# A change to a kernel

A Trainium2 kernel in raw Bass. Each change is traced through the code before it is run; then its result is given, and at the end why.

## The inputs

The reference program's inputs, by name, type and shape:

~~~text
L0_attn_x: float32 [2, 4096, 256]
L0_attn_W_el: float32 [256, 24]
L0_attn_b_el: float32 [24]
L0_attn_W_le: float32 [24, 256]
L0_attn_b_le: float32 [256]
L0_ffn_w1: float32 [256, 1024]
L0_ffn_b1: float32 [1024]
L0_ffn_w2: float32 [1024, 256]
L0_ffn_b2: float32 [256]
~~~

## The kernel

This version passes the check below. Parts that the changes do not touch are left out, as marked.

~~~python
import math
import struct
from contextlib import ExitStack
import concourse.bass as bass
from concourse import mybir
F32, F32R, BF16, U32 = mybir.dt.float32, mybir.dt.float32r, mybir.dt.bfloat16, mybir.dt.uint32
ALU = mybir.AluOpType
ACT = mybir.ActivationFunctionType
AX = mybir.AxisListType
P = 128
TOKENS, E, HID, LAT, SYN = 2 * 4096, 256, 1024, 24, 12
TILES = TOKENS // P
CT = 4
CTOK = CT * P
CHUNKS = TILES // CT
KB = E // P
MB = HID // P
HF = E // 2
HR = 4
BANK = 512
W1_PARTS = ((0, 2), (2, 4), (4, 6), (6, MB))
W1_LOADS = ((0, 2), (2, 4), (4, MB))
W2_PARTS = ((0, 2), (2, 4), (4, MB))
W2_LOADS = ((0, 4), (4, MB))
SCALES = (2, 4, 8, 16, 32)
NS = len(SCALES)
PREFIX = [s * s for s in SCALES]
FR = max(PREFIX) // E
FRE = FR * E // P
LN_EPS = 1e-5
SEG = 32
IDLE = 12
HALF = CT // 2
GTOK = HALF * P
HEAD = 1
GROUPS = 3
ROWS = GROUPS * SEG
LOOK = 4
LAST_PIECES = ((0, slice(0, CTOK)), (1, slice(0, GTOK)), (1, slice(GTOK, CTOK)))
SINE = [(-1.0) ** n / math.factorial(2 * n + 1) for n in range(8)]
PAIRS = len(SINE) // 2
COLS = 2 * KB
TOP_WORD = float(struct.unpack("<I", struct.pack("<f", 25.0))[0])
K_MASK = 0
K_CLOG = K_MASK + NS * FRE
K_NUM = K_CLOG + NS * FRE
K_INVN = K_NUM + FRE
K_C1 = K_INVN + NS
K_C2 = K_C1 + COLS
K_ODD = K_C2 + COLS
K_EVEN = K_ODD + PAIRS * COLS
K_WK = K_EVEN + PAIRS * COLS
K_END = K_WK + COLS
S_B1 = 0
S_BLE = S_B1 + MB
S_B2 = S_BLE + KB
S_WEL = S_B2 + KB
S_END = S_WEL + KB * LAT
def build(nc, x, xt, small, latent, w1, w2, ident, consts, basis, codes, out):
    ctx = ExitStack()
    with ctx:
        def sb(name, shape, dt):
            return ctx.enter_context(nc.sbuf_tensor(name, shape, dt))
        def ps(name, shape, dt):
            return ctx.enter_context(nc.psum_tensor(name, shape, dt))
        def sem(name):
            return ctx.enter_context(nc.semaphore(name))
        xt_sb = sb("xt_sb", [P, CHUNKS, KB, CTOK], F32)
        x_sb = [sb(f"x_sb{i}", [P, CT, E], F32) for i in range(2)]
        rows_sb = [sb(f"rows_sb{i}", [P, 2, CTOK], F32) for i in range(2)]
        xn0 = rows_sb[1][:, :, :].rearrange("p a (j e) -> p (a j) e", e=E)
        xc0 = rows_sb[0]
        xn = sb("xn", [P, KB, CTOK], F32)
        uv = sb("uv", [P, KB, CTOK], F32)
        xT_hi = [sb(f"xT_hi{i}", [P, KB, CTOK], F32R) for i in range(2)]
        xT_lo = [sb(f"xT_lo{i}", [P, KB, CTOK], F32R) for i in range(2)]
        uv_hi = sb("uv_hi", [P, KB, CTOK], F32R)
        uv_lo = sb("uv_lo", [P, KB, CTOK], F32R)
        h = [sb(f"h{i}", [P, CTOK], F32) for i in range(2)]
        h_hi = [sb(f"h_hi{i}", [P, CTOK], F32R) for i in range(HR)]
        h_lo = [sb(f"h_lo{i}", [P, CTOK], F32R) for i in range(HR)]
        late = xt_sb[:, CHUNKS - 4:CHUNKS, :, :].rearrange("p c k t -> p (c k t)")
        w1_f = late[:, 0:KB * HID]
        w2_f = late[:, KB * HID:KB * HID + MB * E].rearrange("p (m e) -> p m e", m=MB)
        w1_hi = sb("w1_hi", [P, KB, HID], F32R)
        w1_lo = sb("w1_lo", [P, KB, HID], F32R)
        w2_hi = sb("w2_hi", [P, MB, E], F32R)
        w2_lo = sb("w2_lo", [P, MB, E], F32R)
        small_sb = sb("small_sb", [P, S_END], F32)
        latent_sb = sb("latent_sb", [LAT, 1 + E], F32)
# ... lines 91 to 95 left out
        wel_t = sb("wel_t", [P, 2, KB, LAT], F32)
        basis_sb = sb("basis_sb", [P, KB, HF], F32)
        basis_w = sb("basis_w", [P, KB, HF], F32)
        c_f = sb("c_f", [P, 2, HF], F32)
        c_hi = sb("c_hi", [P, 2, HF], F32R)
        c_lo = sb("c_lo", [P, 2, HF], F32R)
        cw = sb("cw", [P, KB, P], F32R)
        stats = sb("stats", [P, CT, 6], F32)
# ... lines 104 to 123 left out
        filt_w = sb("filt_w", [P, KB], F32)
        word = sb("word", [P, CTOK], BF16)
        rest = sb("rest", [LAT, CTOK], F32)
        cor = sb("cor", [ROWS, CTOK], BF16)
        le_t = sb("le_t", [LAT, 2, HF], F32)
        le_r1 = sb("le_r1", [LAT, 2, HF], F32)
        le_mid = sb("le_mid", [LAT, 2, HF], BF16)
        le3 = sb("le3", [ROWS, 2, HF], BF16)
        p_h = ps("p_h", [P, 2, BANK], F32)
        p_f = ps("p_f", [P, 2, BANK], F32)
        p_s = ps("p_s", [P, 2, BANK], F32)
        p_l = ps("p_l", [P, BANK], F32)
# ... lines 136 to 164 left out
        up_done = sem("up_done")
        gelu_done, h_hi_done, h_lo_done = sem("gelu_done"), sem("h_hi_done"), sem("h_lo_done")
        down_done = sem("down_done")
        lat_done, wave_done = sem("lat_done"), sem("wave_done")
        rest_done, bits_done, checked = sem("rest_done"), sem("bits_done"), sem("checked")
        syn_done, cor_done, le_done = sem("syn_done"), sem("cor_done"), sem("le_done")
        ffn_added, sums_added, summed = sem("ffn_added"), sem("sums_added"), sem("summed")
        tail_down, tail_out = sem("tail_down"), sem("tail_out")
        link, pool_link = sem("link"), sem("pool_link")
        x_rows = x.rearrange("b s e -> (b s) e").rearrange("(p t) e -> p (t e)", p=P)
        rows_dram = nc.dram_tensor("rows_dram", (2, 2, P * CT), F32, kind="Internal").ap()
        CW = CT * E
        def nth(c, par):
            return 8 * (c + par)
        def all_to(c, par):
            return 8 * (c - par) + 16
        def half_tokens(part, g):
            return part[:, :, g * GTOK:(g + 1) * GTOK]
        def half_bank(g):
            return p_s[:, g, :].rearrange("p (k t) -> p k t", k=KB)
        def part_of(loads, m0):
            return [n for n, (a, b) in enumerate(loads) if a <= m0 < b][0]
        def w1_taken(n):
            m0, m1 = W1_PARTS[n]
            a, b = W1_LOADS[part_of(W1_LOADS, m0)]
            piece = w1_f[:, a * KB * P:b * KB * P].rearrange("p (k h) -> p k h", k=KB)
            return piece[:, :, (m0 - a) * P:(m1 - a) * P]
        last_out = out[(CHUNKS - 1) * P:CHUNKS * P, :].rearrange("p (k t) -> p k t", k=KB)
        block = ctx.enter_context(nc.Block())
        @block.sync
        def _(sp):
            x0 = x_sb[0][:, :, :].rearrange("p j e -> p (j e)")
            for cols, arrived in ((slice(0, E), x_first[0]), (slice(E, HALF * E), x_first[1]),
                                  (slice(HALF * E, CW), x_in[0])):
                sp.dma_start(x0[:, cols], x_rows[:, cols]).then_inc(arrived, 16)
            def load_w1(n):
                cols = slice(W1_LOADS[n][0] * KB * P, W1_LOADS[n][1] * KB * P)
                sp.dma_start(w1_f[:, cols], w1[:, cols]).then_inc(w1_in[n], 16)
            def load_w2(n):
                m0, m1 = W2_LOADS[n]
                sp.dma_start(w2_f[:, m0:m1, :].rearrange("p m e -> p (m e)"),
                             w2[:, m0 * E:m1 * E]).then_inc(w2_in[n], 16)
            def load_x(c):
                par = c % 2
                if c >= 2:
                    sp.wait_ge(stat_done, c)
                sp.dma_start(x_sb[par][:, :, :].rearrange("p j e -> p (j e)"),
                             x_rows[:, c * CW:(c + 1) * CW]).then_inc(x_in[par], 16)
            def load_xt(c):
                par = c % 2
                if c >= 2:
                    sp.wait_ge(xt_in[par], 8 * (c - par))
                if c == CHUNKS - 4:
                    sp.wait_ge(w1_ready, len(W1_PARTS))
                    sp.wait_ge(w2_ready, len(W2_PARTS))
                sp.dma_start(xt_sb[:, c, :, :].rearrange("p k t -> p (k t)"),
                             xt[c * P:(c + 1) * P, :]).then_inc(xt_in[par], 16)
            def spread_rows(c):
# ... lines 223 to 232 left out
                elif c == 2:
                    sp.wait_ge(turned, KB)
                else:
                    sp.wait_ge(t0_done, 2)
                sp.dma_start(rows_sb[par][:, :, :].rearrange("p a t -> p (a t)"),
# ... lines 238 to 268 left out
            for n in (0, 2):
                k, tok = LAST_PIECES[n]
                sp.wait_ge(tail_out, n + 1)
                sp.dma_start(last_out[:, k, tok], xt_sb[:, CHUNKS - 1, k, tok]).then_inc(stored, 16)
            sp.wait_ge(stored, 16 * (CHUNKS - 1 + len(LAST_PIECES)))
        @block.gpsimd
        def _(pool):
# ... lines 276 to 281 left out
            links = [0]
            def then(ins):
                links[0] += 1
                ins.then_inc(pool_link, 1)
                pool.wait_ge(pool_link, links[0])
            def inverse_root(step, par, tiles=slice(0, CT), mean=True):
                pool.wait_ge(stat_done, step + 1)
                nc.gpsimd.tensor_tensor(var_eps[:, tiles], mv[par][:, tiles, 1], eps[:, tiles],
                                        ALU.add).then_inc(veps_done, 1)
                if mean:
                    nc.gpsimd.tensor_copy(row_nums[par][:, 0, tiles], mv[par][:, tiles, 0]).then_inc(mean_done, 1)
                pool.wait_ge(veps_done, step + 1)
                nc.gpsimd.tensor_tensor(row_nums[par][:, 1, tiles], var_eps[:, tiles], minus_half[:, tiles],
                                        ALU.pow).then_inc(rstd_done, 1)
            def turn(c):
                pool.wait_ge(scaled, c)
                pool.wait_ge(u_lo, c)
                for k, op in enumerate((ALU.add, ALU.subtract)):
                    nc.gpsimd.tensor_tensor(uv[:, k, :], xn[:, 0, :], xn[:, 1, :], op).then_inc(turned, 1)
            for g in range(2):
                inverse_root(g, 0, slice(g * HALF, (g + 1) * HALF), mean=False)
            inverse_root(1 + HEAD, 1)
            pool.wait_ge(angle_made, 1)
# ... lines 305 to 332 left out
        def _(act):
            act.wait_ge(pool_set, 2)
            nc.scalar.activation(early[:], eps[:], ACT.Gelu)
            def columns_hi(c, par):
                act.wait_ge(scaled, c)
                nc.scalar.copy(xT_hi[par][:, :, :], xn[:, :, :]).then_inc(t_hi, 1)
            def turned_hi(c, first=False):
                act.wait_ge(turned, KB * (c + 1))
                if not first:
                    act.wait_ge(wave_done, c)
                nc.scalar.copy(uv_hi[:, :, :], uv[:, :, :]).then_inc(u_hi, 1)
            def latents_rest(c, first=False):
                act.wait_ge(lat_done, c + 1)
                if not first:
                    act.wait_ge(bits_done, c)
                nc.scalar.mul(rest[:], p_l[SEG:SEG + LAT, :], -1.0).then_inc(rest_done, 1)
            def gelu(c, m, first=False):
                act.wait_ge(up_done, MB * c + m + 1)
                if not (first and m < 2):
                    act.wait_ge(h_lo_done, MB * c + m - 1)
                nc.scalar.activation(h[m % 2][:], p_h[:, m % 2, :], ACT.Gelu,
                                     bias=small_sb[:, S_B1 + m:S_B1 + m + 1]).then_inc(gelu_done, 1)
            def hidden_hi(c, m, first=False):
                act.wait_ge(gelu_done, MB * c + m + 1)
                if not (first and m < HR):
                    act.wait_ge(down_done, MB * c + m + 1 - HR)
                nc.scalar.copy(h_hi[m % HR][:], h[m % 2][:]).then_inc(h_hi_done, 1)
            def chunk(c, par):
                for m in range(MB):
                    gelu(c, m)
                    hidden_hi(c, m)
                    if m == 0:
                        latents_rest(c)
                    if m == 1:
                        turned_hi(c)
                    if m == 4:
                        columns_hi(c + 1, 1 - par)
            def first_branch_chunk(c, par):
                for m in range(MB):
                    gelu(c, m)
                    hidden_hi(c, m)
                    if m == 0:
                        latents_rest(c - 1, first=True)
                    if m == 2:
                        latents_rest(c)
                        turned_hi(c)
                    if m == 4:
                        columns_hi(c + 1, 1 - par)
            def last_chunk(c):
                for m in range(MB):
                    gelu(c, m)
                    hidden_hi(c, m)
                    if m == 0:
                        latents_rest(c)
                    if m == 1:
                        turned_hi(c)
                k, tok = LAST_PIECES[1]
                act.wait_ge(tail_out, 2)
                act.dma_start(last_out[:, k, tok], xt_sb[:, CHUNKS - 1, k, tok]).then_inc(stored, 16)
            def w1_part_hi(n):
                cols = slice(W1_PARTS[n][0] * P, W1_PARTS[n][1] * P)
                act.wait_ge(w1_in[part_of(W1_LOADS, W1_PARTS[n][0])], 16)
                nc.scalar.copy(w1_hi[:, :, cols], w1_taken(n)).then_inc(w1_hi_ready, 1)
            def w2_part_hi(n):
                m0, m1 = W2_PARTS[n]
                act.wait_ge(w2_in[part_of(W2_LOADS, m0)], 16)
                nc.scalar.copy(w2_hi[:, m0:m1, :], w2_f[:, m0:m1, :]).then_inc(w2_hi_ready, 1)
            w1_part_hi(0)
            for g in range(2):
# ... lines 402 to 460 left out
        def _(dve):
# ... lines 462 to 465 left out
            links = [0]
            def then(ins):
                links[0] += 1
                ins.then_inc(link, 1)
                dve.wait_ge(link, links[0])
            def statistics(c, par):
                dve.wait_ge(x_in[par], all_to(c, par))
                for j in range(CT):
                    last = nc.vector.bn_stats(stats[:, j, :], x_sb[par][:, j, :])
                last.then_inc(stats_made, 1)
            def aggregate(par, tiles=range(CT)):
                for j in tiles:
                    last = nc.vector.bn_aggr(mv[par][:, j, :], stats[:, j, :])
                last.then_inc(stat_done, 1)
            def columns(c):
                return xt_sb[:, bass.ds(c, 1), :, :].rearrange("p c k t -> p (c k) t")
            def to_halves(numbers):
                return numbers.unsqueeze(1).broadcast_to([P, KB, CTOK])
            def centre(c, par):
                dve.wait_ge(xt_in[par], all_to(c, par))
                dve.wait_ge(rows_in[par], nth(c, par))
                if not (isinstance(c, int) and c == 1):
                    dve.wait_ge(turned, KB * c)
                    dve.wait_ge(t_hi, c - 1)
                nc.vector.tensor_tensor(xn[:, :, :], columns(c), to_halves(rows_sb[par][:, 0, :]),
                                        ALU.subtract).then_inc(centred, 1)
            def scale(c, par):
                dve.wait_ge(centred, c)
                nc.vector.tensor_tensor(xn[:, :, :], xn[:, :, :], to_halves(rows_sb[par][:, 1, :]),
                                        ALU.mult).then_inc(scaled, 1)
            def columns_lo(c, par):
                dve.wait_ge(t_hi, c)
                nc.vector.tensor_tensor(xT_lo[par][:, :, :], xn[:, :, :], xT_hi[par][:, :, :].bitcast(F32),
                                        ALU.subtract).then_inc(t_lo, 1)
            def turned_lo(c):
                dve.wait_ge(u_hi, c + 1)
                nc.vector.tensor_tensor(uv_lo[:, :, :], uv[:, :, :], uv_hi[:, :, :].bitcast(F32),
                                        ALU.subtract).then_inc(u_lo, 1)
            def hidden_lo(c, m):
                dve.wait_ge(h_hi_done, MB * c + m + 1)
                nc.vector.tensor_tensor(h_lo[m % HR][:], h[m % 2][:], h_hi[m % HR][:].bitcast(F32),
                                        ALU.subtract).then_inc(h_lo_done, 1)
            def take_bits(c, par):
                dve.wait_ge(rest_done, c + 1)
                nc.vector.scalar_tensor_tensor(out=word[SEG * par:SEG * par + LAT, :], in0=p_l[0:LAT, :],
                                               scalar=latent_sb[:, 0:1], in1=rest[:],
                                               op0=ALU.add, op1=ALU.is_gt).then_inc(bits_done, 1)
            def correct(c, gone=1):
                dve.wait_ge(checked, c + 1 + gone)
                nc.vector.tensor_scalar(cor[:], p_g[0:ROWS, :].bitcast(U32), TOP_WORD, None,
                                        ALU.is_gt).then_inc(cor_done, 1)
            def take_checks(c):
                dve.wait_ge(checked, c + 1)
                nc.vector.tensor_scalar(word[3 * SEG:3 * SEG + SYN, :], p_g[3 * SEG:3 * SEG + SYN, :], 0.5, None,
                                        ALU.is_gt).then_inc(syn_done, 1)
            def add_ffn(c):
                dve.wait_ge(down_done, MB * (c + 1))
                for k in range(KB):
                    xc = columns(c)[:, k, :]
                    nc.vector.scalar_tensor_tensor(out=xc, in0=p_f[:, k, :], scalar=bias[:, k:k + 1], in1=xc,
                                                   op0=ALU.add, op1=ALU.add).then_inc(ffn_added, 1)
            def add_sums(c):
                dve.wait_ge(le_done, c + 1)
                dve.wait_ge(ffn_added, KB * (c + 1))
                for k in range(KB):
                    xc = columns(c)[:, k, :]
                    nc.vector.tensor_tensor(xc, p_s[:, 0, :], xc, ALU.add).then_inc(sums_added, 1)
            def add_differences(c):
                dve.wait_ge(sums_added, KB * (c + 1))
                for k, op in ((0, ALU.add), (1, ALU.subtract)):
                    xc = columns(c)[:, k, :]
                    nc.vector.tensor_tensor(xc, xc, p_s[:, 1, :], op).then_inc(summed, 1)
            def chunk(c, par):
                b = c - 1
                statistics(c + 1, 1 - par)
                add_ffn(b)
                dve.wait_ge(stats_made, c + HEAD + 2)
                hidden_lo(c, 0)
                aggregate(1 - par)
                take_bits(c, par)
                hidden_lo(c, 1)
                turned_lo(c)
                hidden_lo(c, 2)
                correct(b)
                take_checks(c)
                hidden_lo(c, 3)
                centre(c + 1, 1 - par)
                scale(c + 1, 1 - par)
                hidden_lo(c, 4)
                add_sums(b)
                columns_lo(c + 1, 1 - par)
                hidden_lo(c, 5)
                add_differences(b)
                hidden_lo(c, 6)
                hidden_lo(c, 7)
            def first_branch_chunk(c, par):
                b = c - 1
                statistics(c + 1, 1 - par)
                dve.wait_ge(stats_made, c + HEAD + 2)
                hidden_lo(c, 0)
                aggregate(1 - par)
                take_bits(b, 1 - par)
                add_ffn(b)
                hidden_lo(c, 1)
                hidden_lo(c, 2)
                turned_lo(c)
                take_checks(b)
                take_bits(c, par)
                hidden_lo(c, 3)
                centre(c + 1, 1 - par)
                scale(c + 1, 1 - par)
                hidden_lo(c, 4)
                correct(b)
                take_checks(c)
                columns_lo(c + 1, 1 - par)
                hidden_lo(c, 5)
                add_sums(b)
                hidden_lo(c, 6)
                add_differences(b)
                hidden_lo(c, 7)
            def last_chunk(c, par):
                b = c - 1
                add_ffn(b)
                hidden_lo(c, 0)
                take_bits(c, par)
                hidden_lo(c, 1)
                turned_lo(c)
                hidden_lo(c, 2)
                correct(b)
                take_checks(c)
                hidden_lo(c, 3)
                hidden_lo(c, 4)
                add_sums(b)
                add_differences(b)
                hidden_lo(c, 5)
                correct(c)
                hidden_lo(c, 6)
                dve.wait_ge(le_done, c + 1)
                for k in range(KB):
                    xc = xt_sb[:, c, k, :]
                    nc.vector.scalar_tensor_tensor(out=xc, in0=p_s[:, 0, :], scalar=bias[:, k:k + 1], in1=xc,
                                                   op0=ALU.add, op1=ALU.add).then_inc(sums_added, 1)
                hidden_lo(c, 7)
                add_differences(c)
                dve.wait_ge(summed, KB * (c + 1))
                for k, tok in LAST_PIECES:
                    dve.wait_ge(tail_down, k + 1)
                    xc = xt_sb[:, c, k, tok]
                    nc.vector.tensor_tensor(xc, p_f[:, k, tok], xc, ALU.add).then_inc(tail_out, 1)
            def w1_part_lo(n):
                cols = slice(W1_PARTS[n][0] * P, W1_PARTS[n][1] * P)
                dve.wait_ge(w1_hi_ready, n + 1)
                nc.vector.tensor_tensor(w1_lo[:, :, cols], w1_taken(n), w1_hi[:, :, cols].bitcast(F32),
                                        ALU.subtract).then_inc(w1_ready, 1)
            def w2_part_lo(n):
                m0, m1 = W2_PARTS[n]
                dve.wait_ge(w2_hi_ready, n + 1)
                nc.vector.tensor_tensor(w2_lo[:, m0:m1, :], w2_f[:, m0:m1, :], w2_hi[:, m0:m1, :].bitcast(F32),
                                        ALU.subtract).then_inc(w2_ready, 1)
            def normalise(g):
                dve.wait_ge(rstd_done, g + 1)
                for j in range(g * HALF, (g + 1) * HALF):
                    last = nc.vector.tensor_scalar(xn0[:, j, :], x_sb[0][:, j, :], mv[0][:, j, 0:1],
                                                   row_nums[0][:, 1, j:j + 1], ALU.subtract, ALU.mult)
                last.then_inc(xn0_done, 1)
            for j in range(HALF):
                dve.wait_ge(x_first[j], 16)
                last = nc.vector.bn_stats(stats[:, j, :], x_sb[0][:, j, :])
            last.then_inc(stats_made, 1)
            dve.wait_ge(stats_made, 1)
            aggregate(0, range(HALF))
            dve.wait_ge(x_in[0], 16)
            for j in range(HALF, CT):
                last = nc.vector.bn_stats(stats[:, j, :], x_sb[0][:, j, :])
            last.then_inc(stats_made, 1)
            dve.wait_ge(stats_made, 2)
            aggregate(0, range(HALF, CT))
            for g in range(2):
                normalise(g)
            w1_part_lo(0)
            for g in range(2):
                dve.wait_ge(t0_hi, g + 1)
                nc.vector.tensor_tensor(half_tokens(xT_lo[0], g), half_bank(g), half_tokens(xT_hi[0], g).bitcast(F32),
                                        ALU.subtract).then_inc(t0_lo, 1)
            table = [P, NS, FRE]
            masks = con[:, K_MASK:K_MASK + NS * FRE].rearrange("p (s f) -> p s f", f=FRE)
            logs = con[:, K_CLOG:K_CLOG + NS * FRE].rearrange("p (s f) -> p s f", f=FRE)
            numbers = con[:, K_NUM:K_NUM + FRE].unsqueeze(1).broadcast_to(table)
            values = fr_v[:, :].unsqueeze(1).broadcast_to(table)
            w1_part_lo(1)
            first_rows = p_s[:, :, :].rearrange("p g (a t) -> p (g a) t", t=P)[:, :, 0]
            nc.vector.tensor_copy(fr_v[:, :], first_rows).then_inc(fr_taken, 1)
            dve.wait_ge(fr_taken, 1)
            dve.wait_ge(con_in, 16)
            then(nc.vector.tensor_tensor(fr_a[:], values, masks, ALU.mult))
            nc.vector.tensor_reduce(fr_s[:, 0, :], fr_a[:], AX.X, ALU.add).then_inc(part_sums, 1)
            hidden_lo(0, 0)
            w2_part_lo(0)
            dve.wait_ge(fr_summed, 1)
            then(nc.vector.tensor_tensor(fr_s[:, 1, :], p_g[:, 0:NS], con[:, K_INVN:K_INVN + NS], ALU.mult))
            then(nc.vector.tensor_tensor(fr_b[:], values, fr_s[:, 1, :].unsqueeze(2).broadcast_to(table), ALU.is_gt))
            then(nc.vector.tensor_tensor(fr_a[:], fr_b[:], masks, ALU.mult))
            nc.vector.tensor_reduce(fr_s[:, 2, :], fr_a[:], AX.X, ALU.add).then_inc(part_counts, 1)
            w1_part_lo(2)
            hidden_lo(0, 1)
            statistics(1, 1)
            dve.wait_ge(stats_made, 3)
            aggregate(1)
            hidden_lo(0, 2)
            dve.wait_ge(fr_counted, 1)
            then(nc.vector.tensor_scalar(fr_s[:, 3, :], p_g[:, 8:8 + NS], 1.0, None, ALU.max))
            then(nc.vector.tensor_tensor(fr_b[:], numbers, fr_s[:, 3, :].unsqueeze(2).broadcast_to(table), ALU.is_equal))
            then(nc.vector.tensor_tensor(fr_a[:], fr_b[:], logs, ALU.mult))
            nc.vector.tensor_reduce(fr_d[:, 0:1], fr_a[:].rearrange("p s f -> p (s f)"), AX.X,
                                    ALU.add).then_inc(logged, 1)
            w1_part_lo(3)
            w2_part_lo(1)
            hidden_lo(0, 3)
            dve.wait_ge(dim_made, 1)
            dim = fr_d[:, 1:2]
            then(nc.vector.tensor_scalar(dim, p_g[:, 16:17], 1.0, 2.0, ALU.max, ALU.min))
            then(nc.vector.scalar_tensor_tensor(out=scaled_d[:], in0=dim.broadcast_to([P, COLS]), scalar=0.2,
                                                in1=con[:, K_C2:K_C2 + COLS], op0=ALU.mult, op1=ALU.add))
            nc.vector.scalar_tensor_tensor(out=angle[:], in0=scaled_d[:], scalar=dim, in1=con[:, K_C1:K_C1 + COLS],
                                           op0=ALU.mult, op1=ALU.subtract).then_inc(angle_made, 1)
            w2_part_lo(2)
            hidden_lo(0, 4)
            dve.wait_ge(small_in, 16)
            wel = small_sb[:, S_WEL:S_END].rearrange("p (k l) -> p k l", k=KB)
            other = wel[:, 1, :].unsqueeze(1).broadcast_to([P, KB, LAT])
            nc.vector.tensor_tensor(wel_t[:, 0, :, :], wel[:, 0, :].unsqueeze(1).broadcast_to([P, KB, LAT]), other, ALU.add)
            for k in range(KB):
                last = nc.vector.tensor_tensor(wel_t[:, 1, k, :], wel[:, k, :], wel[:, 1 - k, :], ALU.subtract)
            last.then_inc(wel_turned, 1)
            then(nc.vector.tensor_tensor(bias[:], small_sb[:, S_BLE:S_BLE + KB], small_sb[:, S_B2:S_B2 + KB], ALU.add))
            dve.wait_ge(latent_in, 16)
            nc.vector.tensor_tensor(le_t[:, 0, :], latent_sb[:, 1:1 + HF], latent_sb[:, 1 + HF:1 + E], ALU.add)
            nc.vector.tensor_tensor(le_t[:, 1, :], latent_sb[:, 1:1 + HF], latent_sb[:, 1 + HF:1 + E],
                                    ALU.subtract).then_inc(le_turned, 1)
            hidden_lo(0, 5)
            hidden_lo(0, 6)
            centre(1, 1)
            scale(1, 1)
            hidden_lo(0, 7)
            columns_lo(1, 1)
            dve.wait_ge(xc0_made, 1)
            for k, op in enumerate((ALU.add, ALU.subtract)):
                nc.vector.tensor_tensor(uv[:, k, :], xc0[:, 0, :], xc0[:, 1, :], op).then_inc(turned, 1)
            dve.wait_ge(c_hi_ready, 1)
            nc.vector.tensor_tensor(c_lo[:, :, :], c_f[:, :, :], c_hi[:, :, :].bitcast(F32), ALU.subtract)
            dve.wait_ge(cw_hi_ready, 1)
            latent_made = p_g[:, SEG:SEG + KB * LAT].rearrange("p (k l) -> p k l", k=KB)
            nc.vector.tensor_tensor(cw[:, :, SEG:SEG + LAT], latent_made, cw[:, :, 0:LAT].bitcast(F32),
                                    ALU.subtract).then_inc(c_ready, 1)
            dve.wait_ge(le_first, 1)
            nc.vector.scalar_tensor_tensor(out=le_r1[:], in0=le_t[:], scalar=0.5, in1=le3[0:LAT, :, :],
                                           op0=ALU.mult, op1=ALU.subtract).then_inc(le_rest, 1)
            turned_lo(0)
            dve.wait_ge(le_second, 1)
            nc.vector.tensor_tensor(le3[2 * SEG:2 * SEG + LAT, :, :], le_r1[:], le_mid[:],
                                    ALU.subtract).then_inc(le_ready, 1)
            dve.wait_ge(xt_in[0], 16)
            first_branch_chunk(1, 1)
            with dve.Fori(1, CHUNKS // 2 - 1) as i:
                for u in range(2):
                    chunk(2 * i + u, u)
            chunk(CHUNKS - 2, 0)
            last_chunk(CHUNKS - 1, 1)
        @block.tensor
        def _(pe):
            mm = nc.tensor.matmul
            def up(c, par, m, first=False):
                if m == 0 and not first:
                    pe.wait_ge(t_lo, c)
                for n, (m0, _) in enumerate(W1_PARTS):
                    if first and m == m0:
                        pe.wait_ge(*((w1_hi_ready, 1) if n == 0 else (w1_ready, n + 1)))
                if not (first and m < 2):
                    pe.wait_ge(gelu_done, MB * c + m - 1)
                groups = 2 if first and m == 0 else 1
                for g in range(groups):
                    tok = slice(g * CTOK // groups, (g + 1) * CTOK // groups)
                    n = 0
                    for w, xp in ((w1_hi, xT_hi), (w1_lo, xT_hi), (w1_hi, xT_lo)):
                        if groups == 2:
                            if w is w1_lo and g == 0:
                                pe.wait_ge(w1_ready, 1)
                            elif w is w1_hi:
                                pe.wait_ge(t0_hi if xp is xT_hi else t0_lo, g + 1)
                        for k in range(KB):
                            last = mm(p_h[:, m % 2, tok], w[:, k, m * P:(m + 1) * P], xp[par][:, k, tok],
                                      start=(n == 0), stop=(n == 3 * KB - 1))
                            n += 1
                last.then_inc(up_done, 1)
            def down(c, m, first=False):
                pe.wait_ge(h_hi_done, MB * c + m + 1)
                if m == 0 and not first:
                    pe.wait_ge(ffn_added, KB * c)
                for n, (m0, _) in enumerate(W2_PARTS):
                    if first and m == m0:
                        pe.wait_ge(w2_ready, n + 1)
                r = m % HR
                for a in range(2):
                    for w in (w2_hi, w2_lo):
                        mm(p_f[:, a, :], w[:, m, a * HF:(a + 1) * HF], h_hi[r][:], start=(m == 0 and w is w2_hi), stop=False,
                           skip_group_check=True)
                pe.wait_ge(h_lo_done, MB * c + m + 1)
                for a in range(2):
                    last = mm(p_f[:, a, :], w2_hi[:, m, a * HF:(a + 1) * HF], h_lo[r][:], start=False, stop=(m == MB - 1),
                              skip_group_check=True)
                last.then_inc(down_done, 1)
            def last_down(c, m):
                pe.wait_ge(h_lo_done, MB * c + m + 1)
                r = m % HR
                for a in range(2):
                    for n, (w, hp) in enumerate(((w2_hi, h_hi), (w2_lo, h_hi), (w2_hi, h_lo))):
                        last = mm(p_f[:, a, :], w[:, m, a * HF:(a + 1) * HF], hp[r][:], start=False, stop=(n == 2),
                                  skip_group_check=True)
                    last.then_inc(tail_down, 1)
            def latents(c, par, first=False):
                if not first:
                    pe.wait_ge(bits_done, c)
                n = 0
                for xp in (xT_hi, xT_lo):
                    for k in range(KB):
                        last = mm(p_l[:, :], cw[:, k, :], xp[par][:, k, :], start=(n == 0), stop=(n == 2 * KB - 1))
                        n += 1
                last.then_inc(lat_done, 1)
            def filtered(c, first=False):
                pe.wait_ge(u_lo, c + 1)
                if not first:
                    pe.wait_ge(summed, KB * c)
                for k in range(2):
                    for n, (w, xp) in enumerate(((c_hi, uv_hi), (c_lo, uv_hi), (c_hi, uv_lo))):
                        last = mm(p_s[:, k, :], w[:, k, :], xp[:, k, :], start=(n == 0), stop=False,
                                  skip_group_check=True)
                last.then_inc(wave_done, 1)
            def checks(c, par):
                if isinstance(c, int) and c == 0:
                    pe.wait_ge(bits_done, 1)
                elif isinstance(c, int) and c == CHUNKS:
                    pe.wait_ge(syn_done, c)
                else:
                    pe.wait_ge(bits_done, c + 1)
                    pe.wait_ge(syn_done, c)
                mm(p_g[:, :], code[:, par, :], word[:], start=True, stop=True).then_inc(checked, 1)
            def le_products(c):
                pe.wait_ge(cor_done, c + 1)
                for a in range(2):
                    last = mm(p_s[:, a, :], le3[:, a, :], cor[:], start=False, stop=True, skip_group_check=True)
                last.then_inc(le_done, 1)
            def chunk(c, par):
                b = c - 1
                for m in range(MB):
                    up(c, par, m)
                    if m == 0:
                        latents(c, par)
                    if m == 1:
                        filtered(b)
                    if m >= 2:
                        down(c, m - 2)
                    if m == 2:
                        checks(c, par)
                    if m == 4:
                        le_products(b)
                down(c, MB - 2)
                down(c, MB - 1)
            def first_branch_chunk(c, par):
                b = c - 1
                for m in range(MB):
                    up(c, par, m)
                    if m == 0:
                        pe.wait_ge(c_ready, 1)
                        latents(b, 1 - par, first=True)
                    if m == 2:
                        latents(c, par)
                        filtered(b, first=True)
                    if m >= 2:
                        down(c, m - 2)
                    if m == 2:
                        pe.wait_ge(code_ready, 1)
                        pe.wait_ge(word_set, 3)
                        checks(b, 1 - par)
                    if m == 4:
                        checks(c, par)
                    if m == 5:
                        pe.wait_ge(le_ready, 2)
                        le_products(b)
                down(c, MB - 2)
                down(c, MB - 1)
            def last_chunk(c, par):
                b = c - 1
                for m in range(MB):
                    up(c, par, m)
                    if m == 0:
                        latents(c, par)
                    if m == 1:
                        filtered(b)
                    if m >= 2:
                        down(c, m - 2)
                    if m == 2:
                        checks(c, par)
                    if m == 4:
                        le_products(b)
                        checks(c + 1, 1 - par)
                    if m == 6:
                        filtered(c)
                        le_products(c)
                down(c, MB - 2)
                last_down(c, MB - 1)
            def circulant():
                for k in range(KB):
                    pe.wait_ge(basis_wd, k + 1)
                    last = mm(p_l[:, k * HF:(k + 1) * HF], basis_sb[:, k, :], basis_w[:, k, :], start=True, stop=True,
                              skip_group_check=True)
                last.then_inc(c_made, 1)
            def latent_weights():
                pe.wait_ge(c_copied, 1)
                pe.wait_ge(wel_turned, 1)
                for a in range(2):
                    last = mm(p_g[:, SEG:SEG + KB * LAT], c_f[:, a, :], wel_t[:, a, :, :].rearrange("p k l -> p (k l)"),
                              start=(a == 0), stop=(a == 1), skip_group_check=True)
                last.then_inc(cw_made, 1)
            def summed_over(at, n, parts, ready, done):
                pe.wait_ge(ready, 1)
                mm(p_g[:, at:at + n], ones[:], parts, start=True, stop=True, skip_group_check=True).then_inc(done, 1)
            pe.wait_ge(idle_set, 1)
            for _ in range(IDLE):
                mm(p_f[:, 0, :], idle[:, 0:P], idle[:], start=True, stop=True)
            pe.wait_ge(id_in, 16)
            for g in range(2):
                pe.wait_ge(xn0_done, g + 1)
                for k in range(KB):
                    for j in range(HALF):
                        last = nc.tensor.transpose(half_bank(g)[:, k, j * P:(j + 1) * P],
                                                   xn0[:, g * HALF + j, k * P:(k + 1) * P], id_sb[:])
                last.then_inc(t0_done, 1)
            pe.wait_ge(pool_set, 3)
            for m in range(LOOK):
                up(0, 0, m, first=True)
                if m == 2:
                    summed_over(0, NS, fr_s[:, 0, :], part_sums, fr_summed)
            for m in range(MB):
                down(0, m, first=True)
                if m == 0:
                    summed_over(8, NS, fr_s[:, 2, :], part_counts, fr_counted)
                if m == 1:
                    summed_over(16, 1, fr_d[:, 0:1], logged, dim_made)
                if m == 5:
                    circulant()
                if m == 6:
                    latent_weights()
                if m + LOOK < MB:
                    up(0, 0, m + LOOK, first=True)
            first_branch_chunk(1, 1)
            with pe.Fori(1, CHUNKS // 2 - 1) as i:
                for u in range(2):
                    chunk(2 * i + u, u)
            chunk(CHUNKS - 2, 0)
            last_chunk(CHUNKS - 1, 1)
def constants():
    import numpy as np
    f4 = np.float32
    con = np.zeros((P, K_END), f4)
    lx = np.log(np.array(SCALES, np.float64))
    n = len(SCALES)
    den = n * np.sum(lx * lx) - np.sum(lx) ** 2
    coef = -(n * lx - np.sum(lx)) / den
    at = np.arange(FRE)
    row, half = 2 * (at // (2 * KB)) + at % 2, at // 2 % KB
    number = (E * row + P * half + np.arange(P)[:, None] + 1).reshape(P, 1, FRE)
    con[:, K_MASK:K_MASK + NS * FRE] = (number <= np.array(PREFIX)[:, None]).reshape(P, NS * FRE)
    con[:, K_CLOG:K_CLOG + NS * FRE] = (np.log(number) * coef[:, None]).reshape(P, NS * FRE)
    con[:, K_NUM:K_NUM + FRE] = number[:, 0]
    con[:, K_INVN:K_INVN + NS] = [1.0 / n for n in PREFIX]
    r = np.arange(E)
    freq = np.where(r <= E // 2, r, r - E // 2)
    r = np.argsort(freq % 2, kind="stable")
    freq = freq[r]
    ang = 2.0 * np.pi * ((freq[:, None] * np.arange(HF)[None, :]) % E) / E
    basis = np.where((r <= E // 2)[:, None], np.cos(ang), np.sin(ang)).astype(f4)
    ka = (freq / E).astype(f4) + f4(1e-8)
    weight = np.where((r == 0) | (r == E // 2), 1.0, 2.0) / E
    by_block = lambda v: v.reshape(KB, P).T
    ka = ka.astype(np.float64)
    con[:, K_C1:K_C1 + KB] = by_block(np.pi - ka)
    con[:, K_C1 + KB:K_C1 + COLS] = by_block(np.pi / 2 + ka)
    con[:, K_C2:K_C2 + KB] = by_block(1.0 + 0.5 * ka)
    con[:, K_C2 + KB:K_C2 + COLS] = by_block(1.0 + 0.1 * ka * ka)
    con[:, K_ODD:K_ODD + PAIRS * COLS] = np.repeat(SINE[1::2], COLS)
    con[:, K_EVEN:K_EVEN + PAIRS * COLS] = np.repeat(SINE[0::2], COLS)
    con[:, K_WK:K_WK + KB] = by_block(weight)
    con[:, K_WK + KB:K_WK + COLS] = 1.0
    a = np.array([[1, 1, 1, 0, 1, 1, 1, 0, 0, 0, 1, 1], [1, 1, 0, 1, 1, 1, 0, 0, 0, 1, 1, 0],
                  [1, 0, 1, 1, 1, 0, 0, 0, 1, 1, 0, 1], [0, 1, 1, 1, 0, 0, 0, 1, 1, 0, 1, 1],
                  [0, 0, 0, 0, 1, 1, 1, 1, 1, 1, 1, 1], [1, 1, 1, 1, 0, 0, 0, 0, 0, 0, 0, 0],
                  [0, 0, 0, 0, 1, 1, 1, 1, 0, 0, 0, 0], [1, 1, 0, 0, 1, 1, 0, 0, 1, 1, 0, 0],
                  [1, 0, 1, 0, 1, 0, 1, 0, 1, 0, 1, 0], [0, 1, 0, 1, 0, 1, 0, 1, 0, 1, 0, 1],
                  [1, 0, 0, 1, 1, 0, 0, 1, 1, 0, 0, 1], [0, 1, 1, 0, 0, 1, 1, 0, 0, 1, 1, 0]], np.int64)
    rows = np.concatenate([a.T, np.eye(SYN, dtype=np.int64)], axis=1)
    codes = np.zeros((P, 2, P), f4)
    fixed = np.zeros((P, GROUPS, SEG), f4)
    for par in range(2):
        here, before = SEG * par, SEG * (1 - par)
        codes[here:here + LAT, par, ROWS:ROWS + SYN] = rows.T
        fixed[:] = 0.0
        fixed[before:before + LAT, :, 0:LAT] = 25.0 * np.eye(LAT)[:, None, :]
        fixed[2 * SEG, :, 0:LAT] = 9.5
        fixed[ROWS:ROWS + SYN, :, 0:SYN] = (1.0 - 13.0 * np.eye(SYN))[:, None, :]
        codes[:, par, 0:ROWS] = fixed.reshape(P, ROWS)
    return np.eye(P, dtype=f4), con, basis, codes.reshape(P, 2 * P)
def layouts(inputs):
    import numpy as np
    x = np.asarray(inputs["L0_attn_x"])
    rows = x.reshape(P, CHUNKS, CT, KB, P).transpose(1, 4, 3, 0, 2)
    first = rows[0].swapaxes(2, 3).reshape(1, P, KB * CTOK)
    xt = np.concatenate([first, rows[1:].reshape(CHUNKS - 1, P, KB * CTOK)]).reshape(CHUNKS * P, KB * CTOK)
    on_rows = lambda v, n: np.asarray(v).reshape(n, P, -1).transpose(1, 0, 2).reshape(P, -1)
    small = np.concatenate([on_rows(inputs["L0_ffn_b1"], MB), on_rows(inputs["L0_attn_b_le"], KB),
# ... lines 985 to 988 left out
    w2 = on_rows(inputs["L0_ffn_w2"], MB)
    return {"x": x, "xt": xt, "small": small, "latent": latent, "w1": w1, "w2": w2}
def kernel(**inputs):
    import numpy as np
    import concourse.bacc as bacc
    from concourse.bass_utils import run_bass_kernel_spmd as run
    nc = bacc.Bacc("TRN2", target_bir_lowering=False, num_devices=1)
    args = []
    arrays = {name: np.ascontiguousarray(a) for name, a in layouts(inputs).items()}
    for name, a in zip(("ident", "consts", "basis", "codes"), constants()):
        arrays[name] = a
    for name, a in arrays.items():
        args.append(nc.dram_tensor(name, a.shape, mybir.dt.from_np(a.dtype), kind="ExternalInput").ap())
    out = nc.dram_tensor("out", (CHUNKS * P, KB * CTOK), F32, kind="ExternalOutput").ap()
    build(nc, *args, out)
    r = run(nc, [arrays], core_ids=[0])
    done = np.asarray(r.results[0]["out"]).reshape(CHUNKS, P, KB, CTOK)
    first = done[0].reshape(P, KB, CT, P).swapaxes(2, 3)[None]
    rows = np.concatenate([first, done[1:].reshape(CHUNKS - 1, P, KB, P, CT)])
    return np.ascontiguousarray(rows.transpose(3, 0, 4, 2, 1)).reshape(2, 4096, E)
~~~

## The check

Each version is built for the chip and then run in the instruction-level simulator with its race detector on. The run must end, and the outputs must be finite and agree with the reference within bounds. A version can fail by a data race, a semaphore race, a deadlock, NaN or inf, wrong values, a read of memory that it has not written, or a refusal by the build. The simulator fills memory that was never written with NaN and refuses most reads of bytes that still belong to an earlier tile. The race detector takes semaphore waits and drains, with what follows from them, as order. Queue order serves between TensorE's matmuls and transposes, except in the row-tile case below; on another engine it does not order a compute instruction's write after an earlier compute instruction's read, whatever the distance. It also counts as data races, when nothing orders them, two engines on one PSUM bank and 32-partition quadrant, reads included; two matmuls from different row tiles of one tiling mode into one bank and quadrant; and two Pool instructions in which different Q7 cores both read or both write the same 16 partitions, the cores being counted from each operand's start partition. A wait on an engine's compute instruction covers its earlier compute instructions. Most reads of SBUF or PSUM bytes last written under another tensor's name are refused, padding included.

## Change 1, to the kernel above

~~~diff
--- before.py
+++ after.py
@@ -605,8 +605,8 @@
                     xc = xt_sb[:, c, k, :]
                     nc.vector.scalar_tensor_tensor(out=xc, in0=p_s[:, 0, :], scalar=bias[:, k:k + 1], in1=xc,
                                                    op0=ALU.add, op1=ALU.add).then_inc(sums_added, 1)
+                add_differences(c)
                 hidden_lo(c, 7)
-                add_differences(c)
                 dve.wait_ge(summed, KB * (c + 1))
                 for k, tok in LAST_PIECES:
                     dve.wait_ge(tail_down, k + 1)
@@ -774,13 +774,15 @@
                     last = mm(p_f[:, a, :], w2_hi[:, m, a * HF:(a + 1) * HF], h_lo[r][:], start=False, stop=(m == MB - 1),
                               skip_group_check=True)
                 last.then_inc(down_done, 1)
-            def last_down(c, m):
-                pe.wait_ge(h_lo_done, MB * c + m + 1)
-                r = m % HR
+            def last_downs(c):
                 for a in range(2):
-                    for n, (w, hp) in enumerate(((w2_hi, h_hi), (w2_lo, h_hi), (w2_hi, h_lo))):
-                        last = mm(p_f[:, a, :], w[:, m, a * HF:(a + 1) * HF], hp[r][:], start=False, stop=(n == 2),
-                                  skip_group_check=True)
+                    for m in (MB - 2, MB - 1):
+                        if a == 0:
+                            pe.wait_ge(h_lo_done, MB * c + m + 1)
+                        r = m % HR
+                        for n, (w, hp) in enumerate(((w2_hi, h_hi), (w2_lo, h_hi), (w2_hi, h_lo))):
+                            last = mm(p_f[:, a, :], w[:, m, a * HF:(a + 1) * HF], hp[r][:], start=False,
+                                      stop=(m == MB - 1 and n == 2), skip_group_check=True)
                     last.then_inc(tail_down, 1)
             def latents(c, par, first=False):
                 if not first:
@@ -871,8 +873,7 @@
                     if m == 6:
                         filtered(c)
                         le_products(c)
-                down(c, MB - 2)
-                last_down(c, MB - 1)
+                last_downs(c)
             def circulant():
                 for k in range(KB):
                     pe.wait_ge(basis_wd, k + 1)
~~~

### Trace

1. The diff, hunk by hunk.
   - Hunk 1, DVE `last_chunk`: `add_differences(c)` moves from after `hidden_lo(c, 7)` to before it. It touches `xt_sb[:, 15]`, `p_s[:, 1, :]`, `sums_added`, `summed`, and the time at which `h_lo_done` reaches 128.
   - Hunk 2, PE: `last_down(c, m)` becomes `last_downs(c)`, looping `a` outside and `m in (6, 7)` inside. It touches both `p_f` banks, `h_hi`/`h_lo` slots 2 and 3, `w2_hi`/`w2_lo`, `h_lo_done` and `tail_down`.
   - Hunk 3, PE `last_chunk`: `down(c, MB - 2)` and `last_down(c, MB - 1)` become one `last_downs(c)`. The waits of `down(c, 6)` on `h_hi_done` and `h_lo_done` go, and so does its `down_done` increment.

2. Constants: TOKENS 8192, TILES 64, CT 4, CHUNKS 16, CTOK 512, MB 8, KB 2, HR 4. The last chunk is c = 15, so MB * c = 120. `chunk` and `first_branch_chunk` are unchanged, so the trips of the `Fori` and chunk 14 reach the same counts as before.

3. Hunk 1: can DVE stall PE by placing `add_differences(15)` before `hidden_lo(15, 7)`? The method waits `dve.wait_ge(sums_added, KB * (c + 1))`, that is 32. `add_sums` gives 2 per chunk for chunks 0 to 14, which makes 30. The two `scalar_tensor_tensor` instructions just before it give 31 and 32. They sit earlier on the same queue behind `le_done` >= 16, so the move adds no new foreign wait. `hidden_lo(15, 7)` was already behind `le_done` 16.

4. Is `le_done` 16 reachable without `hidden_lo(15, 7)`? `le_products(15)` runs at PE m = 6, after `up(15, 6)`, `down(15, 4)` and `filtered(15)`.
   - `up(15, 6)` needs `gelu_done` 125, and `down(15, 4)` needs `h_lo_done` 125, given by `hidden_lo(15, 4)`.
   - `filtered(15)` needs `u_lo` 16 from `turned_lo(15)` and `summed` 30 from `add_differences(14)`; DVE issues both before `hidden_lo(15, 5)`.
   - `le_products(15)` needs `cor_done` 16 from `correct(15)`, issued after `hidden_lo(15, 5)`. That waits `checked` 17, given by `checks(16, 0)` at PE m = 4.
   - `hidden_lo(15, 6)` stands before DVE's `le_done` wait. It needs `h_hi_done` 127: gelu 6 needs `up_done` 127, which `up(15, 6)` gives before `filtered(15)`, and `hidden_hi` 6 needs `down_done` 123 from `down(15, 2)` at m = 4.
   
   None of these waits on the moved instructions.

5. `hidden_lo(15, 7)` itself waits `h_hi_done` 128. `gelu(15, 7)` needs `up_done` 128 and `h_lo_done` 126. `up(15, 7)` is issued at m = 7 after `le_products(15)` and needs `gelu_done` 126. `hidden_hi(15, 7)` needs `down_done` 124, given by `down(15, 3)` at m = 5. PE then runs `down(15, 5)` with `h_lo_done` 126, already available. The chain ends without a cycle.

6. Data order of hunk 1. The adds of `add_differences(15)` read `xc` written by the two preceding instructions; the `sums_added` wait for 32 covers both completions. The Trainium skill (VectorE page) warns that a same-engine read after write is not safe by queue order alone, so this wait is what counts, and it is inside the method. The tail adds read `xc` again behind `dve.wait_ge(summed, KB * (c + 1))`, 32, and it still follows both increments: 30 from chunks 0 to 14, then 31 and 32.

7. Banks during the moved reads: DVE reads `p_s[:, 1, :]` while PE may run `up(15, 7)`, `down(15, 5)` or `last_downs`. Those write `p_h` and `p_f`. The last PE write of `p_s` is `le_products(15)`, closed by `le_done` 16. No printed PE instruction of the last chunk writes `p_s` after it, so no bank of `p_s` is shared at that time.

8. Hunk 2, by hand.
   - a = 0, m = 6: wait `h_lo_done` 127; r = 2; `w2_hi`·`h_hi[2]`, `w2_lo`·`h_hi[2]`, `w2_hi`·`h_lo[2]` into `p_f[:, 0, :]`.
   - a = 0, m = 7: wait 128; r = 3; three products, the last with stop true; then `tail_down` = 1.
   - a = 1, m = 6 and m = 7: no waits, six products into `p_f[:, 1, :]`; then `tail_down` = 2.
   
   The line `last.then_inc(tail_down, 1)` stands at the level of `for m`, so it fires once per `a`, on the m = 7 product.

9. Does the missing `h_hi_done` 127 wait leave the read of `h_hi[2]` unordered with ACT's write? `hidden_lo(15, 6)` has `dve.wait_ge(h_hi_done, MB * c + m + 1)`, 127, before its subtract, and that subtract increments `h_lo_done` to 127. PE's wait for 127 follows from ACT's copy through DVE. For slot 3 the same holds with 128. The a = 1 products stand behind the same waits in the PE stream, so `if a == 0` drops nothing needed.

10. Are slots 2 and 3 refilled while PE still reads them? The last writers are `hidden_hi(15, 6)`, `hidden_hi(15, 7)` and the matching `hidden_lo` instructions. Index 7 is the final one, and no chunk 16 follows. The bytes read are therefore those of m = 6 and m = 7.

11. The dropped `down_done` increment: the old total was 127, the new one is 126 (`down(15, 0)` to `down(15, 5)`). The printed waits are `hidden_hi`, at most 120 + 7 + 1 - 4 = 124, and `add_ffn(14)`, which waits 120. `add_ffn(15)` is never called. All are still reached. The ACT and DVE bodies of the last chunk are printed in full; parts of the SP and pool blocks are left out and cannot be read for this semaphore.

12. Accumulation. `down(15, 0)` opens each `p_f` bank with `start=(m == 0 and w is w2_hi)`, after `ffn_added` 30. Later products use start false, and no other group opens in those banks. The PSUM page of the Trainium skill says a matmul without `first_mm` adds where the bit is set, and the bits of both banks stay set from m = 0. Each bank gets three products for m = 6 and three for m = 7, the same set as before: `down` also summed hi·hi, lo·hi and hi·lo. Only the order across banks changes. The indices `w[:, m, a * HF:(a + 1) * HF]` are unchanged.

13. Overlap on `p_f`: after `tail_down` 1, DVE reads `p_f[:, 0, tok]` while PE writes `p_f[:, 1, :]`. Each is one 512-word fp32 bank of 2 KiB, so the two engines are in different banks. The pieces with k = 1 wait `tail_down` 2, which follows PE's last product. Can DVE read bank 0 before m = 7 has joined? The increment is on the m = 7, n = 2 matmul, and the tensor page says matmuls complete in program order, so every earlier product is in.

14. Output: the waits `tail_out` 1, 2 and 3 and the three stores keep their order and counts, since the loop over `LAST_PIECES` is unchanged. Operands keep dtype and shape (fp32r, 128 by 128 weights, 512 columns), so no new operand form reaches the build.

15. Weighing: no step leaves an unordered access, an unreachable count or a missing product. The riskiest new access is PE's read of `h_hi[2]` without its own `h_hi_done` wait, closed by `dve.wait_ge(h_hi_done, MB * c + m + 1)` ahead of the `h_lo_done` increment. The remaining doubt is a left-out waiter on `down_done` at 127. The forecast is a pass.

Verdict before the run: it passes the check (chance of passing: 95 in 100).

### Result

The version passed the check.

## Why change 1 passed

A near version failed with a data race:

~~~text
PsumBankConflict: PSUM bank conflict (core 0): DVE READ(p_f) and the earlier PE WRITE(p_f) both use PSUM bank 3, partitions 0-31, and nothing orders them: the earlier instruction is PE instruction #1781 and engine DVE is only synchronized with PE instructions through #1778.
Prior Instruction I-2266 :  PE Matmult out=[dt.float32@p_f_set+768:[[1024, 128], [1, 256]]] in=[dt.float32r@h_lo3_set+256:[[512, 128], [1, 256]], dt.float32r@w2_hi_set+1920:[[2048, 128], [1, 128]]] start_tensor_calc=False stop_tensor_calc=True tile_size=(128, 128) tile_position=(0, 0)  update:S[tail_down]++1
[cut]
~~~

From that version to this one:

~~~diff
--- before.py
+++ after.py
@@ -609,6 +609,6 @@
                 hidden_lo(c, 7)
                 dve.wait_ge(summed, KB * (c + 1))
-                for n, (k, tok) in enumerate(LAST_PIECES):
-                    dve.wait_ge(tail_down, n + 1)
+                for k, tok in LAST_PIECES:
+                    dve.wait_ge(tail_down, k + 1)
                     xc = xt_sb[:, c, k, tok]
                     nc.vector.tensor_tensor(xc, p_f[:, k, tok], xc, ALU.add).then_inc(tail_out, 1)
@@ -776,16 +776,13 @@
                 last.then_inc(down_done, 1)
             def last_downs(c):
-                def products(m, a, tok=slice(0, CTOK), last=False):
-                    for n, (w, hp) in enumerate(((w2_hi, h_hi), (w2_lo, h_hi), (w2_hi, h_lo))):
+                for a in range(2):
+                    for m in (MB - 2, MB - 1):
                         if a == 0:
-                            pe.wait_ge(*((h_lo_done, MB * c + m + 1) if hp is h_lo else (h_hi_done, MB * c + m + 1)))
-                        ins = mm(p_f[:, a, tok], w[:, m, a * HF:(a + 1) * HF], hp[m % HR][:, tok], start=False,
-                                 stop=(last and n == 2), skip_group_check=True)
-                    return ins
-                products(MB - 2, 0)
-                products(MB - 1, 0, last=True).then_inc(tail_down, 1)
-                products(MB - 2, 1)
-                for t in range(2):
-                    products(MB - 1, 1, slice(t * GTOK, (t + 1) * GTOK), last=True).then_inc(tail_down, 1)
+                            pe.wait_ge(h_lo_done, MB * c + m + 1)
+                        r = m % HR
+                        for n, (w, hp) in enumerate(((w2_hi, h_hi), (w2_lo, h_hi), (w2_hi, h_lo))):
+                            last = mm(p_f[:, a, :], w[:, m, a * HF:(a + 1) * HF], hp[r][:], start=False,
+                                      stop=(m == MB - 1 and n == 2), skip_group_check=True)
+                    last.then_inc(tail_down, 1)
             def latents(c, par, first=False):
                 if not first:
~~~

The easiest place to break is `p_f`: in the tail DVE adds out of it while PE may still be writing it. The deciding rule is printed in the check and on the Trainium skill's PSUM page: two engines may not be in one PSUM bank and 32-partition quadrant unordered, even at disjoint columns.

In `last_downs`, `last.then_inc(tail_down, 1)` stands after both `m` trips, so value 1 means bank 0 of `p_f` is finished and value 2 means bank 1 is finished. DVE's `dve.wait_ge(tail_down, k + 1)` gives 1, 2, 2 over `LAST_PIECES`. PE works in bank 1 while DVE reads bank 0, and both k = 1 pieces wait for PE's last product.

The near version split the m = 7 products of bank 1 into two token halves, each incrementing `tail_down`, and waited `n + 1`. Piece 1 passed at 2 while the second half was still writing. The message fits: the PE write is at `p_f_set+768`, which is 512 + 256, with 256 columns. It carries the `tail_down` increment, and DVE is synchronized only through #1778 against #1781, three products later. The message names only a DVE read of `p_f`, but piece 1 is the reader: #1778 is the product that raises `tail_down` to 2, the value piece 1 waits for, while piece 0 reads the other bank and piece 2 waits for 3.

On a chip. No chip run of this version is shown, and a pass in the simulator leaves that open.

The trace in hindsight. The forecast was right. Step 13 decided it: banks differ after `tail_down` 1, and the k = 1 pieces wait 2, which follows PE's last product. Step 15 named the `h_hi[2]` read as riskiest; step 9 closes it through `h_lo_done` 127. The near run shows that the bank question of step 13 was the exposed one. Step 11 left open a waiter on `down_done` 127 in left-out lines; the total is now 126, and since the run ended, no such wait blocks it.

To carry over. When matmul products into a PSUM bank are regrouped or split, check that the semaphore value a reader waits for follows every write to that whole bank and quadrant, not only to the columns it reads, except a later write that is itself ordered after that read.
